# Gated linear attention with memory, then a product-key expert feed-forward layer

A Trainium2 kernel in raw Bass, and a series of changes to it. Each change is traced through the code, then its result is given.

The kernel cuts the input into TILES tiles of 128 rows; tile t belongs to sequence `t % BATCH` and chunk `t // BATCH`. Each engine runs the same software pipeline of TILES + STAGES - 1 steps with STAGES = 8, where `t[k]` is the tile `step - k`, or None outside the range. The tensor engine writes its products into PSUM, the scalar and vector engines move them into SBUF and normalise them, GpSimd forms key sums, candidates and powers, and the sync engine loads and stores tiles. `state` holds one running matrix per sequence, which in the version below is read for each tile after the first chunk and increased by the `ds_ps` of each tile before the last chunk. All order between engines comes from counting semaphores, mostly raised once per tile and waited on with the tile index plus one.

## The inputs

The reference program's inputs, by name, type and shape:

~~~text
L0_attn_hidden_states: float32 [8, 2048, 256]
L0_attn_w_q: float32 [256, 256]
L0_attn_w_k: float32 [256, 256]
L0_attn_w_v: float32 [256, 256]
L0_attn_w_o: float32 [256, 256]
L0_attn_gate: float32 [1]
L0_attn_memory: float32 [256, 256]
L0_attn_memory_norm: float32 [256]
L0_ffn_W_up: float32 [1024, 256]
L0_ffn_W_down: float32 [256, 1024]
L0_ffn_W_q: float32 [512, 256]
L0_ffn_keys: float32 [4, 64, 2, 64]
L0_ffn_down_embed: float32 [1024, 256]
L0_ffn_up_embed: float32 [1024, 256]
~~~

## The kernel

This version passes the check below. Parts that the changes do not touch are left out, as marked.

~~~python
import concourse.bass as bass
from concourse import mybir
from contextlib import ExitStack
import math
def sandwich_kernel(nc, hidden, w_q, w_k, w_v, w_o, gate, memory, memory_norm,
                    W_up, W_down, W_rq, keys, down_embed, up_embed, out):
    fp32 = mybir.dt.float32
    ALU = mybir.AluOpType
    ACT = mybir.ActivationFunctionType
    AX = mybir.AxisListType
    BATCH, SEQ, D = hidden.shape
    P = 128
    DC = D // P
    DX = D + 2
    TILES = BATCH * SEQ // P
    CHUNKS = SEQ // P
    INNER = W_up.shape[0]
    IC = INNER // P
    HEADS, NKEYS, SIDES, KDIM = keys.shape
    GROUPS = SIDES * HEADS
    EXPERTS = down_embed.shape[0]
    EC = EXPERTS // P
    XIN = EXPERTS // NKEYS
    TOP = 8
    HALF = 512
    LAST_IN = EXPERTS - 1
    NEAR, WIDE = 2, 2
    FAR = TOP - NEAR
    NCAND = NEAR * TOP + FAR * WIDE
    LN_EPS = 1e-5
    EPS = 1e-6
    SLOTS = 4
    EPS_COL = math.sqrt(D * LN_EPS)
    CONSTS = 11
# ... lines 35 to 37 left out
    with ctx:
        def sb(name, shape, dt=fp32):
            return ctx.enter_context(nc.sbuf_tensor(name, shape, dt))
        def sem(name):
            return ctx.enter_context(nc.semaphore(name))
# ... lines 43 to 83 left out
        NC = HEADS * NCAND
# ... lines 85 to 109 left out
        banks = ctx.enter_context(nc.psum_tensor("banks", [P, 8, HALF], fp32))
# ... lines 111 to 147 left out
        s_exp_qk_ready = sem("exp_qk_ready")
        s_sigma_ready = sem("sigma_ready")
        s_v_in_psum = sem("v_in_psum")
        s_v_ready = sem("v_ready")
        s_sk_in_psum = sem("sk_in_psum")
        s_sk_ready = sem("sk_ready")
        s_scores_in_psum = sem("scores_in_psum")
        s_scores_masked = sem("scores_masked")
        s_mem_in_psum = sem("mem_in_psum")
        s_num_in_psum = sem("num_in_psum")
        s_state_add_in_psum = sem("state_add_in_psum")
        s_state_ready = sem("state_ready")
        s_denominators = sem("denominators")
        s_denominators_inverted = sem("denominators_inverted")
        s_mix_memory_part = sem("mix_memory_part")
        s_mix_ready = sem("mix_ready")
        s_mix_var_eps = sem("mix_var_eps")
        s_mix_rstd = sem("mix_rstd")
        s_x_mid_ready = sem("x_mid_ready")
# ... lines 167 to 229 left out
        LN_X, LN_O, LN_M, LN_Y = range(4)
        def wait(eng, s, value, most=None):
            value = value if most is None else min(value, most)
            if value > 0:
                eng.wait_ge(s, value)
        def alone(eng):
            eng.sem_inc(s_passed, 1)
        STAGES = 8
        def pipeline(body):
            for step in range(TILES + STAGES - 1):
                body([t if 0 <= t < TILES else None for t in range(step, step - STAGES, -1)],
                     STAGES + SLOTS <= step < TILES)
        def seq_of(t):
            return t % BATCH
        def chunk_of(t):
            return t // BATCH
        KEPT = TILES - BATCH
        def square_blocks(w):
            return [w[:, rc, dc * P:(dc + 1) * P] for dc in range(DC) for rc in range(DC)]
        def tall_blocks(w, dc, half):
            return [w[:, rc, dc * P:(dc + 1) * P] for rc in range(4 * half, 4 * half + 4)]
        def flat(wT):
            return wT.rearrange("p c n -> p (c n)")
        def head(x, h):
            return x[:, h, :, :].rearrange("p x y -> p (x y)")
        def per_head(x, width):
            return x.unsqueeze(2).broadcast_to([P, HEADS, width])
        turned = [(square_blocks(w_in), flat(wT[:, :, :]))
# ... lines 258 to 264 left out
        TURNED = len(turned)
        SET_GATE, SET_TURNED, SET_KEYS = 0, 1, 1 + TURNED
        SET_WVO, SET_MEM, SET_ROUTE = SET_KEYS + 1, SET_KEYS + 2, SET_KEYS + 3
        SET_ALL = SET_ROUTE + DC
        GATE_SUM, GATE_ALL = 1, 6
        CENT_WO, CENT_ALL = 2, 6
        ATT_LOADS, LOADS = 5, 3
        block = ctx.enter_context(nc.Block())
        @block.sync
        def _(sp):
            sp.dma_start(row_in[:, 0:1], gate.rearrange("(a n) -> a n", a=1)).then_inc(s_gate_in, 16)
            sp.dma_start(row_in[:, 1:1 + D], memory_norm.rearrange("(a n) -> a n", a=1)).then_inc(s_gate_in, 16)
            for s_in, loads in ((s_w_att, ((wo_in, w_o), (mem_in, memory), (wq_in, w_q), (wk_in, w_k), (wv_in, w_v))),
                                (s_w_up, ((wup_in, W_up),)), (s_w_de, ((de_in, down_embed),)),
                                (s_w_ue, ((ue, up_embed),)), (s_w, ((wdown_in, W_down),))):
                for dst, src in loads:
                    sp.dma_start(dst[:, :, :], src.rearrange("(c p) n -> p c n", p=P)).then_inc(s_in, 16)
            sp.dma_start(wrq_in[:, :, :], W_rq.rearrange("(g n) d -> n g d", n=KDIM)).then_inc(s_w, 16)
            sp.dma_start(keys_in[:, :, :, :], keys.rearrange("h k s n -> k h s n")).then_inc(s_w, 16)
            for dc in range(DC):
                sp.dma_start(mem_x[:, dc, D:D + 1],
                             memory_norm[dc * P:(dc + 1) * P].rearrange("(p a) -> p a", a=1)).then_inc(s_mem_x, 16)
            def body(t, steady):
                if t[7] is not None:
                    sp.wait_ge(s_x_out_ready, t[7] + 1)
                    sp.dma_start(out_tiles[:, chunk_of(t[7]), seq_of(t[7]), :], x_out[:, :]).then_inc(s_x_stored, 16)
                if t[0] is not None:
                    wait(sp, s_x_loaded, 16 * t[0])
                    if not steady:
                        wait(sp, s_x_mid_ready, t[0] - 3)
                    sp.dma_start(x_in[:, t[0] % SLOTS, :], x_tiles[:, chunk_of(t[0]), seq_of(t[0]), :]).then_inc(s_x_loaded, 16)
            pipeline(body)
            sp.wait_ge(s_x_stored, 16 * TILES)
        @block.gpsimd
        def _(pool):
            nc.gpsimd.memset(ident[:, :], 0.0).then_inc(s_const, 1)
            nc.gpsimd.memset(causal[:, :], 1.0).then_inc(s_const, 1)
            nc.gpsimd.memset(minus_half[:, :], -0.5).then_inc(s_const, 1)
            nc.gpsimd.memset(ones_row[:, :], 1.0).then_inc(s_const, 1)
            nc.gpsimd.memset(v_one[:, D:DX], 1.0).then_inc(s_const, 1)
            nc.gpsimd.memset(mem_x[:, :, DX - 1:DX], 0.0).then_inc(s_const, 1)
            for b in range(BATCH):
                nc.gpsimd.memset(state[:, b, :, :], 0.0).then_inc(s_state_zero, 1)
            nc.gpsimd.memset(zero[:, :], 0.0).then_inc(s_const, 1)
            nc.gpsimd.memset(mix[:, D:], EPS_COL).then_inc(s_const, 1)
            nc.gpsimd.memset(y_sb[:, D:], EPS_COL).then_inc(s_const, 1)
            pool.wait_ge(s_const, CONSTS - 2)
            nc.gpsimd.affine_select(out=ident[:, :], in_=ident[:, :], compare_op=ALU.not_equal, fill=1.0, base=0,
                                    pattern=[[-1, P]], channel_multiplier=1).then_inc(s_const, 1)
            nc.gpsimd.affine_select(out=causal[:, :], in_=causal[:, :], compare_op=ALU.is_ge, fill=0.0, base=0,
                                    pattern=[[1, P]], channel_multiplier=-1).then_inc(s_const, 1)
            pool.wait_ge(s_const, CONSTS)
            def power(n, m):
                return nc.gpsimd.tensor_tensor(rstd[:, n, m:m + 1], var_eps[:, n, m:m + 1], minus_half[:, :], ALU.pow)
            def pairs(x, y):
                for a0, na, nb, at0 in ((0, NEAR, TOP, 0), (NEAR, FAR, WIDE, NEAR * TOP)):
                    yield (slice(at0, at0 + na * nb), nb,
                           x[:, :, a0:a0 + na].unsqueeze(3).broadcast_to([P, HEADS, na, nb]),
                           y[:, :, 0:nb].unsqueeze(2).broadcast_to([P, HEADS, na, nb]))
            def candidates(kind, cols, nb):
                return (cand[:, :, kind * NCAND + cols.start:kind * NCAND + cols.stop]
                        .rearrange("p h (a b) -> p h a b", b=nb))
            def key_sums(k):
                return nc.gpsimd.tensor_tensor(sums[:, k, :, :],
                                               scores[:, k, 0:XIN].unsqueeze(2).broadcast_to([P, XIN, NKEYS]),
                                               scores[:, HEADS + k, :].unsqueeze(1).broadcast_to([P, XIN, NKEYS]),
                                               ALU.add)
            def body(t, steady):
                if t[6] is not None:
                    pool.wait_ge(s_head_pairs_summed, 16 * (t[6] + 1))
                    pool.dma_start(wexp[:, HEADS - 1, :], wexp[:, 1, :], accum_op=ALU.add).then_inc(s_heads_summed, 16)
                if t[5] is not None:
                    pool.wait_ge(s_cand_exp_ready, t[5] + 1)
                    pool.wait_ge(s_cand_mask_ready, t[5] + 1)
                    nc.gpsimd.tensor_tensor(cprob[:, :, :], cmask[:, :, :], cdif[:, :, 0:NCAND], ALU.mult).then_inc(s_cand_prob_ready, 1)
                if t[4] is not None:
                    pool.wait_ge(s_x_mid_var_eps, t[4] + 1)
                    power(LN_M, t[4] % 2).then_inc(s_x_mid_rstd, 1)
                if t[5] is not None:
                    pool.wait_ge(s_softmax_inverses, t[5] + 1)
                    pool.wait_ge(s_cand_prob_ready, t[5] + 1)
                    nc.gpsimd.tensor_tensor(z_last[:, :].rearrange("p (h n) -> p h n", h=HEADS), cprob[:, :, :],
                                            per_head(rz[:, t[5] % 2, :], NCAND), ALU.mult).then_inc(s_last_expert_in_ready, 1)
                    pool.wait_ge(s_head_0_weights_ready, t[5] + 1)
                    pool.wait_ge(s_last_expert_weight, t[5] + 1)
                    nc.gpsimd.tensor_tensor(wexp[:, 0, LAST_IN:], wexp[:, 0, LAST_IN:], w_last[:, t[5] % 2:t[5] % 2 + 1], ALU.add).then_inc(s_last_expert_added, 1)
                if t[7] is not None:
                    pool.wait_ge(s_y_var_eps, t[7] + 1)
                    power(LN_Y, t[7] % 2).then_inc(s_y_rstd, 1)
                if t[4] is not None:
                    pool.wait_ge(s_route_scores_ready, t[4] + 1)
                    key_sums(0).then_inc(s_head_0_sums_ready, 1)
                    pool.wait_ge(s_top_keys, t[4] + 1)
                    for kind in range(2):
                        for cols, nb, x, y in pairs(top[:, kind, :, :], top[:, 2, :, :]):
                            last = nc.gpsimd.tensor_tensor(candidates(kind, cols, nb), x, y, ALU.add)
                    last.then_inc(s_candidates_ready, 1)
                if t[5] is not None:
                    pool.wait_ge(s_head_1_weights_ready, t[5] + 1)
                    pool.wait_ge(s_head_2_weights_ready, t[5] + 1)
                    pool.wait_ge(s_head_3_weights_ready, t[5] + 1)
                    pool.wait_ge(s_last_expert_added, t[5] + 1)
                    pool.dma_start(wexp[:, 1::2, :], wexp[:, 0::2, :], accum_op=ALU.add).then_inc(s_head_pairs_summed, 16)
                if t[4] is not None:
                    key_sums(1).then_inc(s_head_1_sums_ready, 1)
                    pool.wait_ge(s_best_ready, t[4] + 1)
                    nc.gpsimd.tensor_tensor(cdif[:, :, :], cand_best[:, :, NCAND:], per_head(best[:, :, 0], NCAND + TOP),
                                            ALU.subtract).then_inc(s_differences_ready, 1)
                    nc.gpsimd.tensor_tensor(neg_max[:, t[4] % 2, :], zero[:, :], best[:, :, 0], ALU.subtract).then_inc(s_neg_max_ready, 1)
                    key_sums(2).then_inc(s_head_2_sums_ready, 1)
                    key_sums(3).then_inc(s_head_3_sums_ready, 1)
                if t[1] is not None:
                    pool.wait_ge(s_x_var_eps, t[1] + 1)
                    power(LN_X, t[1] % 2).then_inc(s_x_rstd, 1)
                if t[3] is not None:
                    pool.wait_ge(s_mix_var_eps, t[3] + 1)
                    power(LN_O, t[3] % 2).then_inc(s_mix_rstd, 1)
            pipeline(body)
        @block.tensor
        def _(pe):
            pe.wait_ge(s_const, CONSTS)
            def setup_bank(n):
                wait(pe, s_set_sb, n - 7)
                return bank[n % 8]
            pe.wait_ge(s_gate_in, 16 * 2)
            nc.tensor.matmul(setup_bank(SET_GATE)[:, 0:1 + D], ones_row[:, :], row_in[:, :],
                             start=True, stop=True).then_inc(s_set_ps, 1)
            come = {0: (s_w_att, ATT_LOADS), 4: (s_w_up, 1), 4 + len(parts): (s_w_de, 1), 4 + 2 * len(parts): (s_w, LOADS)}
            for n, (blocks, _) in enumerate(turned):
# ... lines 394 to 427 left out
            pe.wait_ge(s_cent, CENT_ALL)
            def product(out, chunks, lhs, rhs, start=True, stop=True):
                for c in range(chunks):
                    last = nc.tensor.matmul(out, lhs(c), rhs(c), start=(start and c == 0), stop=(stop and c == chunks - 1))
                return last
            def turn(dst, src):
                for c in range(DC):
                    last = nc.tensor.transpose(dst[:, c * P:(c + 1) * P], src[:, c * P:(c + 1) * P], ident[:, :])
                return last
            pe.wait_ge(s_state_zero, BATCH)
            def body(t, steady):
                if t[4] is not None:
                    pe.wait_ge(s_xn2T_ready, t[4] + 1)
                    product(sc_ps[:, :], DC, lambda c: xn2T[:, t[4] % 2, c, :], lambda c: route[:, c, :]).then_inc(s_route_scores_in_psum, 1)
                if t[3] is not None:
                    wait(pe, s_expert_weights_T_1_ready, t[3] - 2)
                    product(v_ps, DC, lambda c: xn1T[:, c, :], lambda c: wvo[:, c, :]).then_inc(s_v_in_psum, 1)
                if t[6] is not None:
                    pe.wait_ge(s_hidden_1_ready, t[6] + 1)
                    pe.wait_ge(s_hidden_0_ready, t[6] + 1)
                    if not steady:
                        wait(pe, s_y_ready, t[6])
                    product(y_ps, IC, lambda c: hT[:, t[6] % 2, c, :], lambda c: wdownT[:, c, :], stop=False).then_inc(s_y_hidden_in_psum, 1)
                if t[4] is not None:
                    wait(pe, s_head_3_selected, t[4])
                    product(d_ps[1], DC, lambda c: xn2T[:, t[4] % 2, c, :], lambda c: deT[:, c, HALF:]).then_inc(s_down_1_in_psum, 1)
                if t[3] is not None:
                    pe.wait_ge(s_sigma_ready, t[3] + 1)
                    product(at_ps, DC, lambda c: sig[:, t[3] % 2, DC + c, :], lambda c: sig[:, t[3] % 2, c, :]).then_inc(s_scores_in_psum, 1)
                    pe.wait_ge(s_v_ready, t[3] + 1)
                    if t[3] >= BATCH:
                        product(num_ps, DC, lambda c: sig[:, t[3] % 2, c, :], lambda c: state[:, seq_of(t[3]), c, :], stop=False)
                    wait(pe, s_hidden_0_ready, t[3] - 1)
                    product(mem_ps, DC, lambda c: sig[:, t[3] % 2, c, :], lambda c: mem_x[:, c, :]).then_inc(s_mem_in_psum, 1)
                    pe.wait_ge(s_v_ready, t[3] + 1)
                    pe.wait_ge(s_scores_masked, t[3] + 1)
                    nc.tensor.matmul(num_ps, at[:, :], v_one[:, :], start=t[3] < BATCH, stop=True).then_inc(s_num_in_psum, 1)
                    if t[3] < KEPT:
                        for c in range(DC):
                            last = nc.tensor.transpose(sk_ps[:, c * P:(c + 1) * P], sig[:, t[3] % 2, DC + c, :], ident[:, :])
                        last.then_inc(s_sk_in_psum, 1)
                if t[4] is not None:
                    product(d_ps[0], DC, lambda c: xn2T[:, t[4] % 2, c, :], lambda c: deT[:, c, 0:HALF]).then_inc(s_down_0_in_psum, 1)
                if t[2] is not None:
                    pe.wait_ge(s_xn1_ready, t[2] + 1)
                    wait(pe, s_sk_ready, t[2], KEPT)
                    turn(t_ps, xn1).then_inc(s_xn1T_in_psum, 1)
                if t[3] is not None:
                    pe.wait_ge(s_mix_memory_part, t[3] + 1)
                    if t[3] < KEPT:
                        pe.wait_ge(s_sk_ready, t[3] + 1)
                        for c in range(DC):
                            last = nc.tensor.matmul(ds_ps[:, c, :], sk_nat[:, c * P:(c + 1) * P], v_one[:, :], start=True, stop=True)
                        last.then_inc(s_state_add_in_psum, 1)
                if t[6] is not None:
                    pe.wait_ge(s_expert_weights_T_0_ready, t[6] + 1)
                    pe.wait_ge(s_expert_weights_T_1_ready, t[6] + 1)
                    product(y_ps, EC, lambda c: gT[:, t[6] % 2, c, :], lambda c: ue[:, c, :], start=False).then_inc(s_y_in_psum, 1)
                if t[4] is not None:
                    wait(pe, s_state_ready, t[4] + 2, KEPT)
                    for k in range(4):
                        ic = 4 + k
                        last = product(u_ps[1][:, k * P:(k + 1) * P], DC, lambda c: wupT[:, c, ic * P:(ic + 1) * P],
                                       lambda c: xn2T[:, t[4] % 2, c, :])
                    last.then_inc(s_up_1_in_psum, 1)
                    if not steady:
                        wait(pe, s_hidden_0_ready, t[4])
                    for k in range(4):
                        ic = k
# ... lines 497 to 509 left out
                if t[3] is not None:
                    wait(pe, s_xn1T_ready, t[3] + 2, TILES)
                    pe.wait_ge(s_xn2_ready, t[3] + 1)
                    turn(t_ps, xn2).then_inc(s_xn2T_in_psum, 1)
                if t[2] is not None:
                    pe.wait_ge(s_xn1T_ready, t[2] + 1)
                    wait(pe, s_hidden_1_ready, t[2] - 1)
                    for side, w in enumerate((wqT, wkT)):
                        for ec in range(DC):
# ... lines 519 to 523 left out
        def _(act):
# ... lines 525 to 537 left out
            for dc in range(DC):
                act.wait_ge(s_set_ps, SET_ROUTE + dc + 1)
                nc.scalar.copy(route[:, dc, :], bank[(SET_ROUTE + dc) % 8]).then_inc(s_set_sb, 1)
            def body(t, steady):
                if t[3] is not None:
                    act.wait_ge(s_qk_in_psum, t[3] + 1)
                    nc.scalar.activation(flat(rqk), qk_ps[:, :], ACT.Relu).then_inc(s_relu_qk_ready, 1)
                if t[5] is not None:
                    act.wait_ge(s_head_2_weighed, t[5] + 1)
                    nc.scalar.activation(wexp[:, 2, :], prob[:, 2, :], ACT.Silu).then_inc(s_head_2_weights_ready, 1)
                if t[4] is not None:
                    act.wait_ge(s_route_scores_in_psum, t[4] + 1)
                    nc.scalar.copy(flat(scores), sc_ps[:, :]).then_inc(s_route_scores_ready, 1)
                if t[5] is not None:
                    act.wait_ge(s_head_3_weighed, t[5] + 1)
                    nc.scalar.activation(wexp[:, 3, :], prob[:, 3, :], ACT.Silu).then_inc(s_head_3_weights_ready, 1)
                if t[3] is not None:
                    act.wait_ge(s_relu_qk_ready, t[3] + 1)
                    nc.scalar.activation(qk_ps[:, :], qk_ps[:, :], ACT.Exp).then_inc(s_exp_qk_ready, 1)
                    act.wait_ge(s_v_in_psum, t[3] + 1)
                    nc.scalar.copy(v_one[:, 0:D], v_ps).then_inc(s_v_ready, 1)
                if t[5] is not None:
                    act.wait_ge(s_up_0_in_psum, t[5] + 1)
                    nc.scalar.activation(flat(hT[:, t[5] % 2, 0:4, :]), u_ps[0][:, :], ACT.Silu).then_inc(s_hidden_0_ready, 1)
                if t[4] is not None:
                    act.wait_ge(s_differences_ready, t[4] + 1)
                    nc.scalar.activation(cdif[:, :, :], cdif[:, :, :], ACT.Exp).then_inc(s_cand_exp_ready, 1)
                if t[3] is not None:
                    if t[3] < KEPT:
                        act.wait_ge(s_sk_in_psum, t[3] + 1)
                        nc.scalar.copy(sk_nat[:, :], sk_ps).then_inc(s_sk_ready, 1)
                    act.wait_ge(s_denominators_inverted, t[3] + 1)
                    nc.scalar.activation(mix[:, 0:D], mem_ps[:, 0:D], ACT.Copy, scale=rden[:, t[3] % 2, 0:1]).then_inc(s_mix_memory_part, 1)
                if t[4] is not None:
                    act.wait_ge(s_head_0_sums_ready, t[4] + 1)
                    act.wait_ge(s_neg_max_ready, t[4] + 1)
                    nc.scalar.activation(prob[:, 0, :], head(sums, 0), ACT.Exp, bias=neg_max[:, t[4] % 2, 0:1]).then_inc(s_head_0_prob_ready, 1)
                if t[3] is not None:
                    act.wait_ge(s_mix_ready, t[3] + 1)
                    nc.scalar.activation(mix_sq[:, :], mix[:, :], ACT.Square, scale=D ** -0.5,
                                         accum_out=var_eps[:, LN_O, t[3] % 2:t[3] % 2 + 1]).then_inc(s_mix_var_eps, 1)
                if t[4] is not None:
                    act.wait_ge(s_head_1_sums_ready, t[4] + 1)
                    nc.scalar.activation(prob[:, 1, :], head(sums, 1), ACT.Exp, bias=neg_max[:, t[4] % 2, 1:2]).then_inc(s_head_1_prob_ready, 1)
                    act.wait_ge(s_head_2_sums_ready, t[4] + 1)
                    nc.scalar.activation(prob[:, 2, :], head(sums, 2), ACT.Exp, bias=neg_max[:, t[4] % 2, 2:3]).then_inc(s_head_2_prob_ready, 1)
                    act.wait_ge(s_head_3_sums_ready, t[4] + 1)
                    nc.scalar.activation(prob[:, 3, :], head(sums, 3), ACT.Exp, bias=neg_max[:, t[4] % 2, 3:4]).then_inc(s_head_3_prob_ready, 1)
                if t[6] is not None:
                    act.wait_ge(s_y_in_psum, t[6] + 1)
                    if not steady:
                        wait(act, s_x_out_ready, t[6])
                    nc.scalar.copy(y_sb[:, 0:D], y_ps).then_inc(s_y_ready, 1)
                if t[2] is not None:
                    act.wait_ge(s_xn1T_in_psum, t[2] + 1)
                    nc.scalar.copy(flat(xn1T), t_ps).then_inc(s_xn1T_ready, 1)
                if t[4] is not None:
                    act.wait_ge(s_up_1_in_psum, t[4] + 1)
                    nc.scalar.activation(flat(hT[:, t[4] % 2, 4:8, :]), u_ps[1][:, :], ACT.Silu).then_inc(s_hidden_1_ready, 1)
                    wait(act, s_head_pairs_summed, 16 * t[4])
                    act.wait_ge(s_head_0_weighed, t[4] + 1)
                    nc.scalar.activation(wexp[:, 0, :], prob[:, 0, :], ACT.Silu).then_inc(s_head_0_weights_ready, 1)
                if t[6] is not None:
                    act.wait_ge(s_y_ready, t[6] + 1)
# ... lines 602 to 622 left out
        def _(dve):
# ... lines 624 to 629 left out
            dve.wait_ge(s_gate, 4)
            nc.vector.tensor_tensor(gates[:, 0:1], gtmp[:, 0:1], gtmp[:, 3:4], ALU.mult).then_inc(s_gate, 1)
            nc.vector.tensor_scalar(gates[:, 1:2], gtmp[:, 0:1], -1.0, 1.0, ALU.mult, ALU.add).then_inc(s_gate, 1)
            def centre(w, at0, done):
                chunks = w.shape[1]
                rows = row_sum[:, at0:at0 + chunks]
                nc.vector.reduce_sum(rows, w, axis=AX.X).then_inc(s_cent, 1)
                dve.wait_ge(s_cent, done - 1)
                nc.vector.scalar_tensor_tensor(w, rows.unsqueeze(2).broadcast_to([P, chunks, D]), -1.0 / D, w,
                                               ALU.mult, ALU.add).then_inc(s_cent, 1)
            dve.wait_ge(s_set_sb, SET_TURNED + 1)
            centre(woT, 0, CENT_WO)
# ... lines 642 to 645 left out
            dve.wait_ge(s_const, CONSTS)
            dve.wait_ge(s_state_zero, BATCH)
            def normed(dst, src, n, m):
                return nc.vector.tensor_scalar(dst, src, mv[:, n, m, 0:1], rstd[:, n, m:m + 1], ALU.subtract, ALU.mult)
            def body(t, steady):
                if t[4] is not None:
                    dve.wait_ge(s_x_mid_ready, t[4] + 1)
                    nc.vector.bn_stats(stats[:, LN_M, t[4] % 2, :], x_mid[:, t[4] % SLOTS, :]).then_inc(s_x_mid_stats, 1)
                if t[5] is not None:
                    nc.vector.tensor_tensor(cmask[:, :, :], cand_out, per_head(best[:, :, TOP - 1], NCAND), ALU.is_ge).then_inc(s_cand_mask_ready, 1)
                if t[4] is not None:
                    dve.wait_ge(s_x_mid_stats, t[4] + 1)
                    nc.vector.bn_aggr(mv[:, LN_M, t[4] % 2, :], stats[:, LN_M, t[4] % 2, :]).then_inc(s_x_mid_moments, 1)
                if t[2] is not None:
                    dve.wait_ge(s_x_rstd, t[2] + 1)
                    if not steady:
                        wait(dve, s_xn1T_in_psum, t[2])
                    wait(dve, s_xn1T_in_psum, t[2])
                    normed(xn1[:, :], x_in[:, t[2] % SLOTS, :], LN_X, t[2] % 2).then_inc(s_xn1_ready, 1)
                if t[4] is not None:
                    dve.wait_ge(s_x_mid_moments, t[4] + 1)
                    nc.vector.tensor_scalar(var_eps[:, LN_M, t[4] % 2:t[4] % 2 + 1], mv[:, LN_M, t[4] % 2, 1:2], LN_EPS, None, ALU.add).then_inc(s_x_mid_var_eps, 1)
                if t[5] is not None:
                    dve.wait_ge(s_head_2_sums_ready, t[5] + 1)
                    if not steady:
                        dve.wait_ge(s_head_0_weighed, t[5] + 1)
                    nc.vector.scalar_tensor_tensor(picked[:, 0, :], head(sums, 2), best[:, 2, TOP - 1:TOP], down,
                                                   ALU.is_ge, ALU.mult).then_inc(s_head_2_selected, 1)
                if t[4] is not None:
                    dve.wait_ge(s_x_mid_rstd, t[4] + 1)
                    normed(xn2[:, :], x_mid[:, t[4] % SLOTS, :], LN_M, t[4] % 2).then_inc(s_xn2_ready, 1)
                if t[5] is not None:
                    dve.wait_ge(s_head_1_prob_ready, t[5] + 1)
                    dve.wait_ge(s_head_1_selected, t[5] + 1)
                    nc.vector.scalar_tensor_tensor(prob[:, 1, :], picked[:, 1, :], rz[:, t[5] % 2, 1:2], prob[:, 1, :],
                                                   ALU.mult, ALU.mult).then_inc(s_head_1_weighed, 1)
                    dve.wait_ge(s_head_2_prob_ready, t[5] + 1)
                    dve.wait_ge(s_head_2_selected, t[5] + 1)
                    nc.vector.scalar_tensor_tensor(prob[:, 2, :], picked[:, 0, :], rz[:, t[5] % 2, 2:3], prob[:, 2, :],
                                                   ALU.mult, ALU.mult).then_inc(s_head_2_weighed, 1)
                    dve.wait_ge(s_head_3_sums_ready, t[5] + 1)
                    dve.wait_ge(s_head_1_weighed, t[5] + 1)
                    nc.vector.scalar_tensor_tensor(picked[:, 1, :], head(sums, 3), best[:, 3, TOP - 1:TOP], down,
                                                   ALU.is_ge, ALU.mult).then_inc(s_head_3_selected, 1)
                    dve.wait_ge(s_head_3_prob_ready, t[5] + 1)
                    dve.wait_ge(s_head_3_selected, t[5] + 1)
                    nc.vector.scalar_tensor_tensor(prob[:, 3, :], picked[:, 1, :], rz[:, t[5] % 2, 3:4], prob[:, 3, :],
                                                   ALU.mult, ALU.mult).then_inc(s_head_3_weighed, 1)
                if t[7] is not None:
                    wait(dve, s_x_stored, 16 * t[7])
                    dve.wait_ge(s_y_rstd, t[7] + 1)
                    nc.vector.scalar_tensor_tensor(x_out[:, :], y_sb[:, 0:D], rstd[:, LN_Y, t[7] % 2:t[7] % 2 + 1], x_mid[:, t[7] % SLOTS, :],
# ... lines 698 to 718 left out
                if t[3] is not None:
                    dve.wait_ge(s_scores_in_psum, t[3] + 1)
                    nc.vector.tensor_tensor(at[:, :], at_ps, causal[:, :], ALU.mult).then_inc(s_scores_masked, 1)
                    dve.wait_ge(s_mem_in_psum, t[3] + 1)
                    dve.wait_ge(s_num_in_psum, t[3] + 1)
                    nc.vector.tensor_scalar(dens[:, t[3] % 2, :], den_ps, EPS, None, ALU.max).then_inc(s_denominators, 1)
                if t[4] is not None:
# ... lines 726 to 730 left out
                if t[1] is not None:
                    dve.wait_ge(s_x_moments, t[1] + 1)
                    nc.vector.tensor_scalar(var_eps[:, LN_X, t[1] % 2:t[1] % 2 + 1], mv[:, LN_X, t[1] % 2, 1:2], LN_EPS, None, ALU.add).then_inc(s_x_var_eps, 1)
                if t[4] is not None:
                    dve.wait_ge(s_cand_exp_ready, t[4] + 1)
                    nc.vector.reduce_sum(zsum[:, t[4] % 2, :], cdif[:, :, NCAND:], axis=AX.X).then_inc(s_softmax_sums, 1)
                    dve.wait_ge(s_softmax_sums, t[4] + 1)
                    nc.vector.reciprocal(rz[:, t[4] % 2, :], zsum[:, t[4] % 2, :]).then_inc(s_softmax_inverses, 1)
                if t[3] is not None:
                    dve.wait_ge(s_mix_memory_part, t[3] + 1)
                    nc.vector.scalar_tensor_tensor(mix[:, 0:D], num_ps[:, 0:D], rden[:, t[3] % 2, 1:2], mix[:, 0:D],
                                                   ALU.mult, ALU.add).then_inc(s_mix_ready, 1)
                if t[4] is not None:
                    dve.wait_ge(s_head_0_sums_ready, t[4] + 1)
                    dve.wait_ge(s_down_0_in_psum, t[4] + 1)
                    dve.wait_ge(s_best_ready, t[4] + 1)
                    nc.vector.scalar_tensor_tensor(picked[:, 0, :], head(sums, 0), best[:, 0, TOP - 1:TOP], down,
                                                   ALU.is_ge, ALU.mult).then_inc(s_head_0_selected, 1)
                if t[3] is not None:
                    if t[3] < KEPT:
                        dve.wait_ge(s_state_add_in_psum, t[3] + 1)
                        nc.vector.tensor_tensor(state[:, seq_of(t[3]), :, :], state[:, seq_of(t[3]), :, :], ds_ps, ALU.add).then_inc(s_state_ready, 1)
                if t[4] is not None:
                    dve.wait_ge(s_head_1_sums_ready, t[4] + 1)
                    nc.vector.scalar_tensor_tensor(picked[:, 1, :], head(sums, 1), best[:, 1, TOP - 1:TOP], down,
                                                   ALU.is_ge, ALU.mult).then_inc(s_head_1_selected, 1)
                if t[3] is not None:
                    dve.wait_ge(s_mix_rstd, t[3] + 1)
                    nc.vector.scalar_tensor_tensor(x_mid[:, t[3] % SLOTS, :], mix[:, 0:D], rstd[:, LN_O, t[3] % 2:t[3] % 2 + 1],
                                                   x_in[:, t[3] % SLOTS, :], ALU.mult, ALU.add).then_inc(s_x_mid_ready, 1)
                if t[4] is not None:
                    dve.wait_ge(s_head_0_prob_ready, t[4] + 1)
                    dve.wait_ge(s_softmax_inverses, t[4] + 1)
                    dve.wait_ge(s_head_0_selected, t[4] + 1)
                    nc.vector.scalar_tensor_tensor(prob[:, 0, :], picked[:, 0, :], rz[:, t[4] % 2, 0:1], prob[:, 0, :],
                                                   ALU.mult, ALU.mult).then_inc(s_head_0_weighed, 1)
            pipeline(body)
_INS = ["L0_attn_hidden_states", "L0_attn_w_q", "L0_attn_w_k", "L0_attn_w_v", "L0_attn_w_o", "L0_attn_gate",
        "L0_attn_memory", "L0_attn_memory_norm", "L0_ffn_W_up", "L0_ffn_W_down", "L0_ffn_W_q", "L0_ffn_keys",
        "L0_ffn_down_embed", "L0_ffn_up_embed"]
def kernel(**inputs):
# ... lines 772 to 776 left out
    for name in _INS:
        a = _np.ascontiguousarray(inputs[name])
        arrays[f"in_{name}_dram"] = a
        args.append(nc.dram_tensor(f"in_{name}_dram", a.shape, mybir.dt.from_np(a.dtype), kind="ExternalInput").ap())
    shape = inputs["L0_attn_hidden_states"].shape
    args.append(nc.dram_tensor("out_0_dram", shape, mybir.dt.float32, kind="ExternalOutput").ap())
# ... lines 783 to 786 left out
~~~

## The check

Each version is built for the chip and then run in the instruction-level simulator with its race detector on. The run must end, and the outputs must be finite and agree with the reference within bounds. A version can fail by a data race (a PSUM bank conflict among them), a semaphore race, a deadlock, NaN or inf, wrong values, a read of memory that it has not written, or a refusal by the build. The simulator fills memory that was never written with NaN and refuses most reads of bytes that still belong to an earlier tile.

## Change 1, to the kernel above

~~~diff
--- before.py
+++ after.py
@@ -154,6 +154,7 @@
         s_scores_in_psum = sem("scores_in_psum")
         s_scores_masked = sem("scores_masked")
         s_mem_in_psum = sem("mem_in_psum")
+        s_num_state_in_psum = sem("num_state_in_psum")
         s_num_in_psum = sem("num_in_psum")
         s_state_add_in_psum = sem("state_add_in_psum")
         s_state_ready = sem("state_ready")
@@ -243,7 +244,6 @@
             return t % BATCH
         def chunk_of(t):
             return t // BATCH
-        KEPT = TILES - BATCH
         def square_blocks(w):
             return [w[:, rc, dc * P:(dc + 1) * P] for dc in range(DC) for rc in range(DC)]
         def tall_blocks(w, dc, half):
@@ -455,36 +455,33 @@
                     pe.wait_ge(s_sigma_ready, t[3] + 1)
                     product(at_ps, DC, lambda c: sig[:, t[3] % 2, DC + c, :], lambda c: sig[:, t[3] % 2, c, :]).then_inc(s_scores_in_psum, 1)
                     pe.wait_ge(s_v_ready, t[3] + 1)
-                    if t[3] >= BATCH:
-                        product(num_ps, DC, lambda c: sig[:, t[3] % 2, c, :], lambda c: state[:, seq_of(t[3]), c, :], stop=False)
+                    product(num_ps, DC, lambda c: sig[:, t[3] % 2, c, :], lambda c: state[:, seq_of(t[3]), c, :], stop=False).then_inc(s_num_state_in_psum, 1)
                     wait(pe, s_hidden_0_ready, t[3] - 1)
                     product(mem_ps, DC, lambda c: sig[:, t[3] % 2, c, :], lambda c: mem_x[:, c, :]).then_inc(s_mem_in_psum, 1)
                     pe.wait_ge(s_v_ready, t[3] + 1)
                     pe.wait_ge(s_scores_masked, t[3] + 1)
-                    nc.tensor.matmul(num_ps, at[:, :], v_one[:, :], start=t[3] < BATCH, stop=True).then_inc(s_num_in_psum, 1)
-                    if t[3] < KEPT:
-                        for c in range(DC):
-                            last = nc.tensor.transpose(sk_ps[:, c * P:(c + 1) * P], sig[:, t[3] % 2, DC + c, :], ident[:, :])
-                        last.then_inc(s_sk_in_psum, 1)
+                    nc.tensor.matmul(num_ps, at[:, :], v_one[:, :], start=False, stop=True).then_inc(s_num_in_psum, 1)
+                    for c in range(DC):
+                        last = nc.tensor.transpose(sk_ps[:, c * P:(c + 1) * P], sig[:, t[3] % 2, DC + c, :], ident[:, :])
+                    last.then_inc(s_sk_in_psum, 1)
                 if t[4] is not None:
                     product(d_ps[0], DC, lambda c: xn2T[:, t[4] % 2, c, :], lambda c: deT[:, c, 0:HALF]).then_inc(s_down_0_in_psum, 1)
                 if t[2] is not None:
                     pe.wait_ge(s_xn1_ready, t[2] + 1)
-                    wait(pe, s_sk_ready, t[2], KEPT)
+                    wait(pe, s_sk_ready, t[2])
                     turn(t_ps, xn1).then_inc(s_xn1T_in_psum, 1)
                 if t[3] is not None:
+                    pe.wait_ge(s_sk_ready, t[3] + 1)
                     pe.wait_ge(s_mix_memory_part, t[3] + 1)
-                    if t[3] < KEPT:
-                        pe.wait_ge(s_sk_ready, t[3] + 1)
-                        for c in range(DC):
-                            last = nc.tensor.matmul(ds_ps[:, c, :], sk_nat[:, c * P:(c + 1) * P], v_one[:, :], start=True, stop=True)
-                        last.then_inc(s_state_add_in_psum, 1)
+                    for c in range(DC):
+                        last = nc.tensor.matmul(ds_ps[:, c, :], sk_nat[:, c * P:(c + 1) * P], v_one[:, :], start=True, stop=True)
+                    last.then_inc(s_state_add_in_psum, 1)
                 if t[6] is not None:
                     pe.wait_ge(s_expert_weights_T_0_ready, t[6] + 1)
                     pe.wait_ge(s_expert_weights_T_1_ready, t[6] + 1)
                     product(y_ps, EC, lambda c: gT[:, t[6] % 2, c, :], lambda c: ue[:, c, :], start=False).then_inc(s_y_in_psum, 1)
                 if t[4] is not None:
-                    wait(pe, s_state_ready, t[4] + 2, KEPT)
+                    wait(pe, s_state_ready, t[4] + 2, TILES)
                     for k in range(4):
                         ic = 4 + k
                         last = product(u_ps[1][:, k * P:(k + 1) * P], DC, lambda c: wupT[:, c, ic * P:(ic + 1) * P],
@@ -563,9 +560,8 @@
                     act.wait_ge(s_differences_ready, t[4] + 1)
                     nc.scalar.activation(cdif[:, :, :], cdif[:, :, :], ACT.Exp).then_inc(s_cand_exp_ready, 1)
                 if t[3] is not None:
-                    if t[3] < KEPT:
-                        act.wait_ge(s_sk_in_psum, t[3] + 1)
-                        nc.scalar.copy(sk_nat[:, :], sk_ps).then_inc(s_sk_ready, 1)
+                    act.wait_ge(s_sk_in_psum, t[3] + 1)
+                    nc.scalar.copy(sk_nat[:, :], sk_ps).then_inc(s_sk_ready, 1)
                     act.wait_ge(s_denominators_inverted, t[3] + 1)
                     nc.scalar.activation(mix[:, 0:D], mem_ps[:, 0:D], ACT.Copy, scale=rden[:, t[3] % 2, 0:1]).then_inc(s_mix_memory_part, 1)
                 if t[4] is not None:
@@ -747,9 +743,8 @@
                     nc.vector.scalar_tensor_tensor(picked[:, 0, :], head(sums, 0), best[:, 0, TOP - 1:TOP], down,
                                                    ALU.is_ge, ALU.mult).then_inc(s_head_0_selected, 1)
                 if t[3] is not None:
-                    if t[3] < KEPT:
-                        dve.wait_ge(s_state_add_in_psum, t[3] + 1)
-                        nc.vector.tensor_tensor(state[:, seq_of(t[3]), :, :], state[:, seq_of(t[3]), :, :], ds_ps, ALU.add).then_inc(s_state_ready, 1)
+                    dve.wait_ge(s_state_add_in_psum, t[3] + 1)
+                    nc.vector.tensor_tensor(state[:, seq_of(t[3]), :, :], state[:, seq_of(t[3]), :, :], ds_ps, ALU.add).then_inc(s_state_ready, 1)
                 if t[4] is not None:
                     dve.wait_ge(s_head_1_sums_ready, t[4] + 1)
                     nc.vector.scalar_tensor_tensor(picked[:, 1, :], head(sums, 1), best[:, 1, TOP - 1:TOP], down,
~~~

The change drops the KEPT limits and the `t[3] >= BATCH` guard, so every tile runs the state product into num_ps, the sk_ps transposes, the ds_ps matmuls and the state update, and adds s_num_state_in_psum. Two things are to be checked: whether state holds zeros when the first BATCH tiles read it, and whether every wait on s_sk_ready, s_state_add_in_psum and s_state_ready matches an increment that its engine can reach.

GpSimd zeroes `state` with one memset per `b`, and the tensor engine passes `pe.wait_ge(s_state_zero, BATCH)` before its loop. Tiles 0 to BATCH - 1 each select a different block, so each reads one that no update has touched. A tile's own update waits for `s_state_add_in_psum`, raised by a later matmul; the Trainium skill (TensorE: Matmul & The Clock Gate) states that matmuls complete in program order, so the read comes first. The product opens `num_ps` with `start` at `c == 0`, and the closing matmul with `start=False` adds to it. The first tiles add zero. `num_ps` is free by then: the tensor engine has waited for the tile's `s_v_ready`, which the scalar engine raises after its `act.wait_ge(s_mix_ready, t[3] + 1)` for the tile before, and the write of `mix` holds the last printed read of `num_ps`.

Every printed use of `KEPT` is replaced, and `s_sk_ready`, `s_state_add_in_psum` and `s_state_ready` now each rise TILES times. `wait(pe, s_sk_ready, t[2])` asks for t[3] + 1, and the transposes of t[3] stand earlier in that body. The scalar copy stands where it stood for tiles below `KEPT`, ahead of the scalar waits for `s_y_in_psum`, `s_xn1T_in_psum` and `s_up_1_in_psum`, whose products are queued behind the tensor wait. `min(t[4] + 2, TILES)` also asks for at most t[3] + 1, and those `ds_ps` matmuls and `s_down_0_in_psum` stand earlier too. Each wait has its increment.

Verdict: it passes the check.

Result: the version passed the check.

## Change 2, to the kernel above

~~~diff
--- before.py
+++ after.py
@@ -747,9 +747,8 @@
                     nc.vector.scalar_tensor_tensor(picked[:, 0, :], head(sums, 0), best[:, 0, TOP - 1:TOP], down,
                                                    ALU.is_ge, ALU.mult).then_inc(s_head_0_selected, 1)
                 if t[3] is not None:
-                    if t[3] < KEPT:
-                        dve.wait_ge(s_state_add_in_psum, t[3] + 1)
-                        nc.vector.tensor_tensor(state[:, seq_of(t[3]), :, :], state[:, seq_of(t[3]), :, :], ds_ps, ALU.add).then_inc(s_state_ready, 1)
+                    dve.wait_ge(s_state_add_in_psum, t[3] + 1)
+                    nc.vector.tensor_tensor(state[:, seq_of(t[3]), :, :], state[:, seq_of(t[3]), :, :], ds_ps, ALU.add).then_inc(s_state_ready, 1)
                 if t[4] is not None:
                     dve.wait_ge(s_head_1_sums_ready, t[4] + 1)
                     nc.vector.scalar_tensor_tensor(picked[:, 1, :], head(sums, 1), best[:, 1, TOP - 1:TOP], down,
~~~

The change removes the `t[3] < KEPT` guard on the vector engine, so its s_state_add_in_psum wait and its addition of ds_ps into state are issued for every tile. Two things are to be checked: whether s_state_add_in_psum reaches t[3] + 1 for every tile, and whether the s_state_ready wait capped at KEPT keeps the u_ps[1] products ordered after every read of ds_ps.

`s_state_add_in_psum` is raised by the tensor engine's last `ds_ps` matmul, which still stands under `if t[3] < KEPT`. That gives one increment for each of tiles 0 to KEPT - 1, so the count ends at KEPT, which is TILES - BATCH. The vector engine now runs `dve.wait_ge(s_state_add_in_psum, t[3] + 1)` for all TILES tiles. Tile KEPT - 1 asks for KEPT and passes; tile KEPT asks for KEPT + 1, which nothing supplies.

The vector queue stops there, with the write of `x_mid` for tile KEPT behind it. In the same step the tensor engine has to pass `pe.wait_ge(s_xn2_ready, t[3] + 1)` for tile KEPT. The vector engine writes that `xn2` one step later, from that `x_mid`, so the tensor engine stops too.

`wait(pe, s_state_ready, t[4] + 2, KEPT)` never asks for more than KEPT, a count complete with the update of tile KEPT - 1. It would not hold the `u_ps[1]` products behind the added reads of `ds_ps`. This second fault is not met, because the first added read stands directly behind the wait that never ends.

Verdict: it deadlocks.

Result: the version deadlocked.

~~~text
DeadlockException: Deadlock detected!
simulate(): machine quiescent with 18 timeline(s) still parked — deadlock:
  Core 0: DVE is stuck at I-34286 (TensorTensor, kernel.py:751): state_add_in_psum (Sem133)
~~~

## Change 3, on top of change 1

~~~diff
--- before.py
+++ after.py
@@ -656,7 +656,6 @@
                     dve.wait_ge(s_x_rstd, t[2] + 1)
                     if not steady:
                         wait(dve, s_xn1T_in_psum, t[2])
-                    wait(dve, s_xn1T_in_psum, t[2])
                     normed(xn1[:, :], x_in[:, t[2] % SLOTS, :], LN_X, t[2] % 2).then_inc(s_xn1_ready, 1)
                 if t[4] is not None:
                     dve.wait_ge(s_x_mid_moments, t[4] + 1)
~~~

The change deletes the vector engine's unconditional s_xn1T_in_psum wait before normed writes xn1, leaving the copy under `if not steady`. Two things are to be checked: whether in steady steps another wait orders the write of xn1 after turn(t_ps, xn1) for the previous tile, and whether the guarded wait covers every fill and drain step in which xn1 is written.

In step s the vector engine writes `xn1` for tile s - 2. The last reader of the old contents is `turn(t_ps, xn1)` for tile s - 3, which the tensor engine issues in step s - 1. Behind it in that step stand the `ds_ps` matmuls of tile s - 4, without a tile limit in the version it starts from, and the last one raises `s_state_add_in_psum` to s - 3. The vector engine waits for that value in step s - 1, at `dve.wait_ge(s_state_add_in_psum, t[3] + 1)`, before it enters step s. The Trainium skill (TensorE: Matmul & The Clock Gate) describes a transpose as a matmul and says that matmuls complete in program order. That wait therefore covers the turn. Steady steps start at STAGES + SLOTS = 12, so tile s - 4 is at least 8 and exists.

`xn1` is written in steps 2 to TILES + 1. Those outside the steady range are 2 to 11, TILES and TILES + 1, and each issues the guarded wait for t[2], the value that the deleted line repeated. Tile 0 asks for nothing, since no earlier tile reads `xn1`.

Verdict: it passes the check.

Result: the version passed the check.
